# A change to a kernel

A Trainium2 kernel in raw Bass. Each change is traced through the code before it is run; then its result is given, and at the end why.

## The inputs

From the reference program:

~~~python
kernel_name = 'mk_xattn_ffn_d1_seqx_r8_6cf414'
~~~

The reference program's inputs, by name, type and shape:

~~~text
x: float32 [2, 512, 128]
ctx_1024: float32 [2, 77, 128]
L0_xattn_Wq: float32 [128, 128]
L0_xattn_bq: float32 [128]
L0_xattn_Wk: float32 [128, 128]
L0_xattn_bk: float32 [128]
L0_xattn_Wv: float32 [128, 128]
L0_xattn_bv: float32 [128]
L0_ffn_gate_w: float32 [128, 8]
L0_ffn_gate_b: float32 [8]
L0_ffn_w1: float32 [8, 128, 512]
L0_ffn_b1: float32 [8, 512]
L0_ffn_w2: float32 [8, 512, 128]
L0_ffn_b2: float32 [8, 128]
~~~

## The kernel

This version passes the check below. Parts that the changes do not touch are left out, as marked.

~~~python
from contextlib import ExitStack
import concourse.bass as bass
from concourse import mybir
F32 = mybir.dt.float32
BF16 = mybir.dt.bfloat16
F16 = mybir.dt.float16
U32 = mybir.dt.uint32
I32 = mybir.dt.int32
ALU = mybir.AluOpType
ACT = mybir.ActivationFunctionType
AX_X = mybir.AxisListType.X
P = 128
EPS = 1e-5
LOG_TINY = -87.33654
BIG = 4096.0
def xattn_moe_kernel(nc, x, ctx_in, Wq, bq, Wk, bk, Wv, bv, gate_w, gate_b, w1, b1, w2, b2, out):
    B, SQ, D = x.shape
    SKV = ctx_in.shape[1]
    E, _, H = w1.shape
    N = B * SQ
    I = SQ // P
    T = B * I
    S = E - 1
    J = S + T
    C = H // P
    SCALE = 1.0 / float(D) ** 0.5
    EXT = D + E
    ROW = EXT + 2
    RING = 8
    LOG_I, LOG_T, LOG_SQ = (n.bit_length() - 1 for n in (I, T, SQ))
    assert D == P and H == C * P and SKV <= P and B == 2 and E == 8 and T == S + 1
    assert (I, T, SQ) == (1 << LOG_I, 1 << LOG_T, 1 << LOG_SQ)
    rows_dram = nc.dram_tensor("token_rows", [N, ROW], F32).ap()
    with ExitStack() as ctx:
        def sb(name, shape, dt=F32):
            return ctx.enter_context(nc.sbuf_tensor(name, shape, dt))
        def sem(name):
            return ctx.enter_context(nc.semaphore(name))
        bank = [ctx.enter_context(nc.psum_tensor(f"bank{i}", [P, 512], F32)) for i in range(8)]
# ... lines 40 to 51 left out
        before = sb("before", [P, P], BF16)
        ones_bf = sb("ones_bf", [P, P], BF16)
# ... lines 54 to 60 stand in the diff
        token = sb("token", [P, T])
        minus_e = sb("minus_e", [P, E + 1])
# ... lines 63 to 70 left out
        xn, xT = sb("xn", [P, B, I, D]), sb("xT", [P, B, I, P])
        p_sb, pn_sb = sb("p_sb", [P, B, I, SKV]), sb("pn_sb", [P, B, I, SKV])
# ... lines 73 to 80 stand in the diff
        gap, second, pick = sb("gap", [P, T]), sb("second", [P, T]), sb("pick", [P, T])
        first_best, weight, weighted = (sb(n, [P, T]) for n in ("first_best", "weight", "weighted"))
        esum, inv_esum = sb("esum", [P, T]), sb("inv_esum", [P, T])
        r3, f3 = sb("r3", [P, T, E]), sb("f3", [P, T, E])
        chosen = sb("chosen", [P, T + 1, E], BF16)
        ntile, first = sb("ntile", [P, E + 1]), sb("first", [P, E + 1])
        cmp8, cmpj = sb("cmp8", [P, E, T]), sb("cmpj", [1, T, E])
        expert_f = sb("expert_f", [1, T])
        table = sb("table", [1, T + 1], I32)
        rtok, lo, hi = sb("rtok", [P, T], I32), sb("lo", [P, T], I32), sb("hi", [P, T], I32)
# ... lines 91 to 108 stand in the diff
        xb2 = sb("xb2", [P, 2, D])
        y_sb = sb("y_sb", [P, J, D])
        x_loaded = [sem(f"x_loaded{b}") for b in range(B)]
        ctx_loaded, wq_loaded, wk_loaded, wv_loaded = (sem(n) for n in (
            "ctx_loaded", "wq_loaded", "wk_loaded", "wv_loaded"))
        bk_loaded, gate_loaded, experts_loaded, b1_loaded = (sem(n) for n in (
# ... lines 115 to 119 left out
        pool_chain, dve_chain = sem("pool_chain"), sem("dve_chain")
        ident_ready, consts_ready, centre_ready, ones_bf_ready, bv_pad_ready, warm_ready = (sem(n) for n in (
# ... lines 122 to 124 left out
        ctxT_ready, wqT_ready, kT_ready, gwc_ready, score_w_ready, vT_ready, v_ready = (sem(n) for n in (
            "ctxT_ready", "wqT_ready", "kT_ready", "gwc_ready", "score_w_ready", "vT_ready", "v_ready"))
        var_ready, rstd_ready, bv_wide_loaded = sem("var_ready"), sem("rstd_ready"), sem("bv_wide_loaded")
        xn_ready, xT_ps, xT_ready = sem("xn_ready"), sem("xT_ps"), sem("xT_ready")
        s_ps, max_ready, p_ready, pT_ps, pT_ready = (sem(n) for n in (
            "s_ps", "max_ready", "p_ready", "pT_ps", "pT_ready"))
# ... lines 131 to 145 stand in the diff
        xs_ready, xsT_ps, xsT_ready, y_ps, y_ready, y_stored = (sem(n) for n in (
            "xs_ready", "xsT_ps", "xsT_ready", "y_ps", "y_ready", "y_stored"))
        xb2_ready = sem("xb2_ready")
# ... lines 149 to 155 stand in the diff
        def s_tile(b, i, n=SKV + E):
            return s_bank[b][:, i * (SKV + E):i * (SKV + E) + n]
        def x1_tile(b, i):
            return bank[4 + 2 * b + i // 2][:, (i % 2) * EXT:(i % 2 + 1) * EXT]
# ... lines 160 to 163 left out
        def w2_of(j, e, c):
            return w2_sb[:, j + 1, c, :] if j < S else w2_sb[:, bass.ds(e, 1), c, :].rearrange("p a d -> p (a d)")
        def b1_of(j, e, c):
            return b1T[:, j + 1, c:c + 1] if j < S else b1T[:, bass.ds(e, 1), c:c + 1].rearrange("p a c -> p (a c)")
        def b2_of(j, e):
            return b2_wide[:, j + 1, :] if j < S else b2_wide[:, bass.ds(e, 1), :].rearrange("p a d -> p (a d)")
        xsT_bank = [bank[6], bank[0]]
# ... lines 171 to 183 stand in the diff
            sp.dma_start(x_sb[:, 0, :, 0:D], x_dram[0]).then_inc(x_loaded[0], 16)
            sp.dma_start(x_sb[:, 1, :, 0:D], x_dram[1]).then_inc(x_loaded[1], 16)
            sp.dma_start(bk_sb[:, :], bk.rearrange("(d a) -> d a", a=1)).then_inc(bk_loaded, 16)
            sp.dma_start(bq_sb[:, :], bq.rearrange("(d a) -> d a", a=1)).then_inc(bq_loaded, 16)
            sp.dma_start(gw_sb[:, :], gate_w).then_inc(gw_loaded, 16)
            sp.dma_start(bv_col[:, :], bv.rearrange("(d a) -> d a", a=1)).then_inc(bv_col_loaded, 16)
            sp.dma_start(bv_wide[:, 0:D], bv.rearrange("(a d) -> a d", a=1).to_broadcast([SKV, D])).then_inc(bv_wide_loaded, 16)
            sp.dma_start(gb_sb[:, :], gate_b.rearrange("(a e) -> a e", a=1).to_broadcast([P, E])).then_inc(gate_loaded, 16)
            sp.dma_start(b1_sb[:, :], b1.rearrange("e (c q) -> (e c) q", q=P)).then_inc(b1_loaded, 16)
            for lo_e, hi_e in ((1, E // 2), (E // 2, E)):
                sp.dma_start(w1_sb[:, lo_e:hi_e], w1[lo_e:hi_e].rearrange("e d h -> d e h")).then_inc(experts_loaded, 16)
                for e in range(lo_e, hi_e):
# ... lines 196 to 207 stand in the diff
            tiles = sp.value_load(table[0:1, T:T + 1], min_val=T, max_val=J)
            def copy_w1(k):
                e = sp.value_load(table[0:1, k:k + 1], min_val=0, max_val=E - 1)
                sp.dma_start(w1_more[:, k, :], w1_sb[:, bass.ds(e, 1), :].rearrange("p a h -> p (a h)")).then_inc(
                    w1_copied[k], 16)
            sp.wait_ge(experts_loaded, 16 * (2 + S))
            sp.wait_ge(expert0_loaded, 32)
# ... lines 215 to 226 left out
        def _(pool):
            made = [0]
            def step(ins):
                made[0] += 1
                ins.then_inc(pool_chain, 1)
# ... lines 232 to 234 left out
            pool.affine_select(out=ident[:, :], in_=ident[:, :], compare_op=ALU.not_equal, fill=1.0, base=0,
                               pattern=[[-1, P]], channel_multiplier=1).then_inc(ident_ready, 1)
            step(pool.memset(centre[:, :], -1.0 / D))
            pool.wait_ge(pool_chain, made[0])
            pool.affine_select(out=centre[:, :], in_=centre[:, :], compare_op=ALU.not_equal, fill=1.0 - 1.0 / D, base=0,
                               pattern=[[-1, P]], channel_multiplier=1).then_inc(centre_ready, 1)
# ... lines 241 to 246 left out
            def inverse_root(src, dst, b, at):
                pool.wait_ge(var_ready, at)
# ... lines 249 to 252 left out
            pool.affine_select(out=before[:, :], in_=before[:, :], compare_op=ALU.is_gt, fill=0.0, base=0,
                               pattern=[[1, P]], channel_multiplier=-1)
# ... lines 255 to 279 stand in the diff
            def scatter(j):
                pool.wait_ge(y_ready, j + 1)
# ... lines 282 to 290 stand in the diff
            pool.wait_ge(dst_ready, 1)
            def gather_ahead(j):
                if landed(j) > 16:
                    pool.wait_ge(gathered[j % RING], landed(j) - 16)
# ... lines 295 to 308 left out
        def _(act):
# ... lines 310 to 342 left out
            act.activation(vT[:, :, :], bank[2][:, 0:B * SKV].rearrange("p (b s) -> p b s", b=B), ACT.Identity,
                           bias=bv_col[:, 0:1]).then_inc(vT_ready, 1)
# ... lines 345 to 354 left out
            evict_pairs(1, pT, pT_bank, SKV, pT_ps, pT_ready)
            for k in range(2 * B):
# ... lines 357 to 377 stand in the diff
            def relu_half(j):
                e = expert_of(act, j)
                act.wait_ge(act_h_ps, j + 1)
# ... lines 381 to 398 stand in the diff
                    copy_xsT(1)
                elif j + 1 < T:
                    copy_xsT(j + 1)
                    relu_half(j)
                elif j + 1 < J:
                    with act.If(tiles <= j + 1):
                        relu_half(j)
                    with act.Else():
                        copy_xsT(j + 1)
                        relu_half(j)
                        step_and_next(j + 1)
# ... lines 410 to 417 stand in the diff
            def step(ins):
                made[0] += 1
                ins.then_inc(dve_chain, 1)
                return made[0]
            def settled(at=None):
                dve.wait_ge(dve_chain, made[0] if at is None else at)
            def over_e(a, n=E):
                return a.unsqueeze(2).to_broadcast([a.shape[0], a.shape[1], n])
            def over_t(a, n=T):
                return a.unsqueeze(1).to_broadcast([a.shape[0], n, a.shape[1]])
            def variance(src, b, stats, mv, varp):
                for i in range(I):
                    last = step(dve.bn_stats(stats[:, b * I + i, :], src(i)))
# ... lines 431 to 474 left out
            def first_stats(k):
                t = 2 * k
                dve.wait_ge(x1_ps, k + 1)
                dve.bn_stats(stats2[:, t, :], x1_tile(t // I, t % I)[:, 0:D])
            def second_stats(k):
                t = 2 * k + 1
                dve.bn_stats(stats2[:, t, :], x1_tile(t // I, t % I)[:, 0:D]).then_inc(stats_ready, 1)
# ... lines 482 to 493 stand in the diff
                means_at = pair_mean(k)
            first_stats(2)
# ... lines 496 to 503 left out
            def normalized_logits(b):
                dve.wait_ge(x1_ready, 2 * (b + 1))
                dve.wait_ge(rstd_ready, B + b + 1)
                ts = slice(b * I, (b + 1) * I)
                return step(dve.tensor_tensor(zr[:, ts, :], rows[:, b, :, D:EXT], over_e(rstd2[:, ts], E), ALU.mult))
            def logits(b, zr_at):
                ts = slice(b * I, (b + 1) * I)
                settled(zr_at)
                return step(dve.tensor_tensor(z[:, ts, :], zr[:, ts, :], over_t(gb_sb[:, :], I), ALU.add))
            def best_of(b, z_at):
                settled(z_at)
                return [step(dve.max(top[:, t, :], z[:, t, :])) for t in range(b * I, (b + 1) * I)]
# ... lines 516 to 531 stand in the diff
            indices(I - 1, best_at[I - 1])
# ... lines 533 to 536 left out
            dve.tensor_tensor(zd[:, :, :], top[:, :, :], over_e(top[:, :, 0], 8), ALU.subtract).then_inc(zd_ready, 1)
            settled()
            step(dve.scalar_tensor_tensor(out=second[:, :], in0=gap[:, :], scalar=LOG_TINY, in1=top_at[:, :, 1],
                                          op0=ALU.is_gt, op1=ALU.mult))
            settled()
            dve.tensor_tensor(pick[:, :], second[:, :], top_at[:, :, 0], ALU.max).then_inc(pick_ready, 1)
# ... lines 543 to 549 stand in the diff
            settled(first_at)
            dve.tensor_tensor(weight[:, :], first_best[:, :], ez[:, :, 1], ALU.max).then_inc(weight_ready, 1)
            settled(esum_at)
            dve.reciprocal(inv_esum[:, :], esum[:, :]).then_inc(esum_ready, 1)
# ... lines 554 to 633 stand in the diff
                dve.wait_ge(dve_h_ps, j + 1)
                for c in range(HALF, C):
                    dve.tensor_scalar(hT[:, j % 2, c], dve_h_bank[j % 2][:, (c - HALF) * P:(c - HALF + 1) * P],
                                      b1_of(j, e, c), 0.0, ALU.add, ALU.max).then_inc(dve_h_ready, 1)
            def add_b2(j):
# ... lines 639 to 662 stand in the diff
                    add_residual(0)
                elif j + 1 < T:
                    scale_rows(j + 1)
                    add_b2(j - 1)
                    add_residual(j - 2)
                    relu_half(j)
                elif j + 1 < J:
                    with dve.If(tiles <= j + 1):
                        finish(j)
                    with dve.Else():
                        scale_rows(j + 1)
                        add_b2(j - 1)
                        add_residual(j - 2)
                        relu_half(j)
                        step_and_next(j + 1)
                else:
                    finish(j)
            def finish(j):
# ... lines 681 to 683 left out
                add_b2(j)
# ... lines 685 to 694 stand in the diff
                for _ in range(n):
                    pe.matmul(to[:, 0:P], ones_bf[:, :], ones_bf[:, :], start=True, stop=True)
# ... lines 697 to 700 left out
            for b in range(B):
                ins = pe.transpose(bank[0][:, b * SKV:(b + 1) * SKV], ctx_sb[:, b, :], ident[0:SKV, 0:SKV])
# ... lines 703 to 780 left out
            rank = bank[2][:, 0:(T + 1) * E]
            pe.matmul(rank, ones_bf[0:1, :], skip0[:, :, :].rearrange("a t e -> a (t e)"), start=True, stop=False,
                      skip_group_check=True)
            for t in range(T):
                pe.matmul(rank[:, (t + 1) * E:], ones_bf[:, :],
                          chosen[:, t, :].unsqueeze(1).to_broadcast([P, T - t, E]),
                          start=False, stop=False, skip_group_check=True)
# ... lines 788 to 810 stand in the diff
                    pe.wait_ge(w1_copied[j - S], 16)
                pe.wait_ge(xsT_ready, j + 1)
                for c in range(C):
                    to, at, done = ((act_h_bank, c, act_h_ps) if c < HALF else (dve_h_bank, c - HALF, dve_h_ps))
# ... lines 815 to 849 stand in the diff
                elif j + 1 < T:
                    layer1(j)
                    turn_x(j + 1)
                    layer2(j - 1)
                elif j + 1 < J:
                    layer1(j)
                    with pe.If(tiles <= j + 1):
                        layer2(j - 1)
                        layer2(j)
                    with pe.Else():
                        turn_x(j + 1)
                        layer2(j - 1)
                        step_and_next(j + 1)
                else:
                    layer1(j)
# ... lines 865 to 874 stand in the diff
    import numpy as _np
# ... lines 876 to 889 left out
~~~

## The check

Each version is built for the chip and then run in the instruction-level simulator with its race detector on. The run must end, and the outputs must be finite and agree with the reference within bounds. A version can fail by a data race, a semaphore race, a deadlock, NaN or inf, wrong values, a read of memory that it has not written, or a refusal by the build. The simulator fills memory that was never written with NaN and refuses most reads of bytes that still belong to an earlier tile. The race detector takes semaphore waits and drains, with what follows from them, as order. Queue order serves between TensorE's matmuls and transposes, except in the row-tile case below; on another engine it does not order a compute instruction's write after an earlier compute instruction's read, whatever the distance. It also counts as data races, when nothing orders them, two engines on one PSUM bank and 32-partition quadrant, reads included; two matmuls from different row tiles of one tiling mode into one bank and quadrant; and two Pool instructions in which different Q7 cores both read or both write the same 16 partitions, the cores being counted from each operand's start partition. A wait on an engine's compute instruction covers its earlier compute instructions. Most reads of SBUF or PSUM bytes last written under another tensor's name are refused, padding included.

## Change 1, to the kernel above

~~~diff
--- before.py
+++ after.py
@@ -54,7 +54,7 @@
         half = sb("half", [P, I])
         lo_iota = sb("lo_iota", [P, P], F16)
         e_iota = sb("e_iota", [P, E])
-        j_iota = sb("j_iota", [P, J])
+        j_iota = sb("j_iota", [P, T])
         j_less_e = sb("j_less_e", [1, T, E])
         thr = sb("thr", [P, T])
         skip0 = sb("skip0", [1, T + 1, E], BF16)
@@ -73,8 +73,7 @@
         nsmax, ssum, sinv = (sb(n, [P, B, I]) for n in ("nsmax", "ssum", "sinv"))
         pT = sb("pT", [SKV, B, I, P])
         rows = sb("rows", [P, B, I, ROW])
-        stats2, mv2, varp2, rstd2 = (sb("stats2", [P, T, 6]), sb("mv2", [P, T, 2]), sb("varp2", [P, T]),
-                                     sb("rstd2", [P, T]))
+        stats2, varp2, rstd2 = sb("stats2", [P, T, 6]), sb("varp2", [P, T]), sb("rstd2", [P, T])
         zr = sb("zr", [P, T, E])
         z, zd, ez = sb("z", [P, T, E]), sb("zd", [P, T, E]), sb("ez", [P, T, E])
         top, top_at = sb("top", [P, T, 8]), sb("top_at", [P, T, 8], U32)
@@ -91,18 +90,17 @@
         ftok, tile_of = sb("ftok", [P, T]), sb("tile_of", [P, T])
         own_tile, from_own = sb("own_tile", [P, T]), sb("from_own", [P, T])
         moved = sb("moved", [P, T])
-        lo_f, away = sb("lo_f", [P, T]), sb("away", [P, T, P], F16)
-        hit = sb("hit", [P, T, 2, J], F16)
+        chosen_token, own_token = sb("chosen_token", [P, T, S], F16), sb("own_token", [P, T, S], F16)
+        own, own_scale = sb("own", [P, T, S]), sb("own_scale", [P, T, 3, S], BF16)
+        hit, hit_token = sb("hit", [P, T, T]), sb("hit_token", [P, T, T], F16)
+        hit_scale = sb("hit_scale", [P, T, 3, T], BF16)
+        scale, scale_part, scale_rest = sb("scale", [P, T]), sb("scale_part", [P, T, 3], BF16), sb("scale_rest", [P, T])
+        slot_scale = sb("slot_scale", [P, J])
         lo_hot = sb("lo_hot", [P, T, P], F16)
         src_row, dst_row = sb("src_row", [P, J], U32), sb("dst_row", [P, J], U32)
-        emptyv = sb("emptyv", [P, J])
-        row_int, part_p, part_b, part_i, part_pb = (sb(n, [P, J], I32) for n in ("row_int", "part_p", "part_b", "part_i", "part_pb"))
-        part_ie = sb("part_ie", [P, J])
+        empty = sb("empty", [P, J])
         b2_wide = sb("b2_wide", [P, E, D])
-        neg_mean, own_scale = sb("neg_mean", [P, T]), sb("own_scale", [P, T])
-        centred = sb("centred", [P, T, D])
-        first_hot = sb("first_hot", [P, T, P])
-        own_mask, home_hot = sb("own_mask", [P, T]), sb("home_hot", [P, T, P])
+        home_hot = sb("home_hot", [P, T, P])
         gat = sb("gat", [P, J, ROW])
         xs, xsT = sb("xs", [P, 2, D]), sb("xsT", [P, 2, P])
         hT = sb("hT", [P, 2, C, P])
@@ -131,15 +129,18 @@
         pn_ready, x1_ps, stats_ready = sem("pn_ready"), sem("x1_ps"), sem("stats_ready")
         xg_ready, x1_ready, zd_ready, ez_ready = (sem(n) for n in ("xg_ready", "x1_ready", "zd_ready", "ez_ready"))
         pick_ready, weight_ready, esum_ready = sem("pick_ready"), sem("weight_ready"), sem("esum_ready")
-        lo_f_ready, away_ready, act_hot_ready = sem("lo_f_ready"), sem("away_ready"), sem("act_hot_ready")
-        lo_ready, pool_hot_ready, means_ready = sem("lo_ready"), sem("pool_hot_ready"), sem("means_ready")
-        chosen_ready, rank_ps, hot_ready, slot_ps = (sem(n) for n in (
-            "chosen_ready", "rank_ps", "hot_ready", "slot_ps"))
-        rows_ready, rows_stored = sem("rows_ready"), sem("rows_stored")
+        lo_ready, dve_hot_ready, pool_hot_ready = sem("lo_ready"), sem("dve_hot_ready"), sem("pool_hot_ready")
+        chosen_ready, rank_ps, chosen_token_ready, scale_ready, parts_ready = (sem(n) for n in (
+            "chosen_ready", "rank_ps", "chosen_token_ready", "scale_ready", "parts_ready"))
+        rows_stored = sem("rows_stored")
+        own_token_ready, own_ps, own_scale_ready, own_scale_ps = (sem(n) for n in (
+            "own_token_ready", "own_ps", "own_scale_ready", "own_scale_ps"))
+        hit_token_ready, late_ps, hit_scale_ready, late_scale_ps = (sem(n) for n in (
+            "hit_token_ready", "late_ps", "hit_scale_ready", "late_scale_ps"))
         src_ready, dst_ready, table_ready = sem("src_ready"), sem("dst_ready"), sem("table_ready")
-        neg_mean_ready, centred_ready, own_scale_ready = sem("neg_mean_ready"), sem("centred_ready"), sem("own_scale_ready")
-        act_first_ready, dve_first_ready = sem("act_first_ready"), sem("dve_first_ready")
-        own_mask_ready, act_home_ready, dve_home_ready = sem("own_mask_ready"), sem("act_home_ready"), sem("dve_home_ready")
+        late_src_ready = sem("late_src_ready")
+        own_ready, act_home_ready, dve_home_ready, home_ps = (sem(n) for n in (
+            "own_ready", "act_home_ready", "dve_home_ready", "home_ps"))
         gathered = [sem(f"gathered{k}") for k in range(RING)]
         w1_copied = [sem(f"w1_copied{k}") for k in range(T)]
         late_stored = [sem(f"late_stored{j}") for j in range(T, J)]
@@ -149,7 +150,7 @@
         act_h_ps, act_h_ready, dve_h_ps, dve_h_ready = (sem(n) for n in (
             "act_h_ps", "act_h_ready", "dve_h_ps", "dve_h_ready"))
         x_dram = x.rearrange("b (p i) d -> b p i d", i=I)
-        rows_store = rows_dram.rearrange("(p t) c -> p t c", t=T)
+        rows_store = rows_dram.rearrange("(b p i) c -> b p (i c)", b=B, i=I)
         out_dram = out.rearrange("b s d -> (b s) d")
         s_bank = [bank[0], bank[1]]
         pT_bank, xT_bank = [[bank[2], bank[0]], [bank[3], bank[1]]], [[bank[6], bank[7]], [bank[4], bank[5]]]
@@ -171,13 +172,14 @@
         act_h_bank, dve_h_bank = [bank[4], bank[2]], [bank[5], bank[3]]
         y_bank = [bank[7], bank[1]]
         HALF = C // 2
-        POOL_HOT, ACT_HOT = 3, 2
-        GATHERED_FIRST = list(range(1, RING))
+        POOL_HOT = 1
         def landed(j):
             return 16 * (j // RING + (1 if j % RING else 0))
-        ACT_FIRST, DVE_FIRST, FIRST_ORDER = (3, 4, 1, 2), (0, 5, 6, 7), (3, 0, 4, 1, 5, 2, 6, 7)
-        ACT_HOME, DVE_HOME, HOME_ORDER, HOME_EARLY = (0, 1, 2, 3), (4, 5, 6, 7), (0, 1, 4, 2, 5, 3, 6, 7), 3
-        WARM_START, WARM_CTX, WARM_WQ, WARM_ROUTER, WARM_RANK = 28, 9, 5, 80, 44
+        ACT_HOME, DVE_HOME, HOME_ORDER = (0, 1, 2, 3, 4, 5), (6, 7), (0, 1, 6, 2, 7, 3, 4, 5)
+        home_bank = bank[7][:, 0:EXT + 1]
+        own_slot, own_slot_scale = bank[3][:, 0:S], bank[3][:, S:4 * S].rearrange("p (k j) -> p k j", k=3)
+        late_slot, late_slot_scale = bank[1][:, 0:T], bank[1][:, T:4 * T].rearrange("p (k j) -> p k j", k=3)
+        WARM_START, WARM_CTX, WARM_WQ, WARM_ROUTER, WARM_RANK, WARM_OWN, WARM_HOME = 28, 9, 5, 80, 28, 6, 8
         block = ctx.enter_context(nc.Block())
         @block.sync
         def _(sp):
@@ -196,12 +198,7 @@
                     sp.dma_start(w2_sb[:, e], w2[e].rearrange("(c p) d -> p c d", p=P)).then_inc(experts_loaded, 16)
             sp.dma_start(b2_wide[:, :, :], b2.rearrange("e d -> (e d)").rearrange("(a f) -> a f", a=1)
                          .to_broadcast([P, E * D])).then_inc(b2_loaded, 16)
-            for b in range(B):
-                sp.wait_ge(x1_ready, 2 * (b + 1))
-                sp.dma_start(rows_store[:, b * I:(b + 1) * I, 0:EXT], rows[:, b, :, 0:EXT]).then_inc(rows_stored, 16)
-            sp.wait_ge(means_ready, B)
-            sp.wait_ge(rows_ready, 1)
-            sp.dma_start(rows_store[:, :, EXT:], rows[:, :, :, EXT:].rearrange("p b i c -> p (b i) c")).then_inc(rows_stored, 16)
+            sp.wait_ge(rows_stored, 16 * B)
             sp.dma_start(w1_sb[:, 0], w1[0]).then_inc(expert0_loaded, 16)
             sp.dma_start(w2_sb[:, 0], w2[0].rearrange("(c p) d -> p c d", p=P)).then_inc(expert0_loaded, 16)
             sp.wait_ge(table_ready, 1)
@@ -255,25 +252,35 @@
             pool.memset(minus_e[:, :], -1.0)
             pool.memset(ntile[:, 0:1], 0.0)
             pool.memset(chosen[:, T, :], 0.0)
-            for tensor, pattern, base, scale in ((lo_iota, [[1, P]], 0, 0), (e_iota, [[1, E]], 0, 0), (j_iota, [[1, J]], 0, 0),
-                                                 (j_less_e, [[1, T], [-1, E]], S - 1, 0), (thr, [[P, T]], P, 0),
-                                                 (token, [[1, T]], 0, T)):
-                at = tensor[:, :, :] if tensor is j_less_e else tensor[:, :]
-                last = pool.iota(at, pattern=pattern, base=base, channel_multiplier=scale,
+            for tensor, pattern, base, step_p in ((lo_iota, [[1, P]], 0, 0), (e_iota, [[1, E]], 0, 0), (j_iota, [[1, T]], S, 0),
+                                                  (j_less_e, [[1, T], [-1, E]], S - 1, 0), (thr, [[P, T]], P, 0),
+                                                  (token, [[SQ, B], [1, I]], 1, I)):
+                at = (tensor[:, :, :] if tensor is j_less_e else
+                      tensor[:, :].rearrange("p (b i) -> p b i", b=B) if tensor is token else tensor[:, :])
+                last = pool.iota(at, pattern=pattern, base=base, channel_multiplier=step_p,
                                  allow_small_or_imprecise_dtypes=True)
             last.then_inc(consts_ready, 1)
             for b in range(B):
                 inverse_root(varp2, rstd2, b, B + b + 1)
+            pool.wait_ge(chosen_ready, 1)
+            pool.tensor_tensor(chosen_token[:, :, :], chosen[:, 0:T, 1:], token[:, :].unsqueeze(2).to_broadcast([P, T, S]),
+                               ALU.mult).then_inc(chosen_token_ready, 1)
             pool.wait_ge(weight_ready, 1)
             step(pool.tensor_tensor(weighted[:, :], weight[:, :], rstd2[:, :], ALU.mult))
             pool.wait_ge(pool_chain, made[0])
             pool.wait_ge(esum_ready, 1)
-            pool.tensor_tensor(rows[:, :, :, EXT + 1], weighted[:, :].rearrange("p (b i) -> p b i", b=B),
-                               inv_esum[:, :].rearrange("p (b i) -> p b i", b=B), ALU.mult).then_inc(rows_ready, 1)
+            pool.tensor_tensor(scale[:, :], weighted[:, :], inv_esum[:, :], ALU.mult).then_inc(scale_ready, 1)
+            pool.wait_ge(scale_ready, 1)
+            step(pool.tensor_copy(scale_part[:, :, 0], scale[:, :]))
             pool.wait_ge(lo_ready, 1)
             for t in range(T - POOL_HOT, T):
                 ins = pool.tensor_scalar(lo_hot[:, t, :], lo_iota[:, :], lo[:, t:t + 1], None, ALU.is_equal)
             ins.then_inc(pool_hot_ready, 1)
+            pool.wait_ge(pool_chain, made[0])
+            step(pool.tensor_tensor(scale_part[:, :, 1], scale[:, :], scale_part[:, :, 0], ALU.subtract))
+            step(pool.tensor_tensor(scale_rest[:, :], scale[:, :], scale_part[:, :, 0], ALU.subtract))
+            pool.wait_ge(pool_chain, made[0])
+            pool.tensor_tensor(scale_part[:, :, 2], scale_rest[:, :], scale_part[:, :, 1], ALU.subtract).then_inc(parts_ready, 1)
             def gather(j):
                 pool.indirect_dma_start(gat[:, j, :], None, rows_dram,
                                         bass.IndirectOffsetOnAxis(src_row[:, j:j + 1], 0)).then_inc(gathered[j % RING], 16)
@@ -282,9 +289,12 @@
                 pool.indirect_dma_start(out_dram, bass.IndirectOffsetOnAxis(dst_row[:, j:j + 1], 0), y_sb[:, j, :], None,
                                         bounds_check=N - 1, oob_is_err=False).then_inc(
                                             y_stored if j < T else late_stored[j - T], 16)
-            pool.wait_ge(rows_stored, 16 * (B + 1))
+            pool.wait_ge(rows_stored, 16 * B)
             pool.wait_ge(src_ready, 1)
-            for j in GATHERED_FIRST:
+            for j in range(1, S):
+                gather(j)
+            pool.wait_ge(late_src_ready, 1)
+            for j in range(S, RING):
                 gather(j)
             pool.wait_ge(table_ready, 1)
             tiles = pool.value_load(table[0:1, T:T + 1], min_val=T, max_val=J)
@@ -357,21 +367,12 @@
                 act.wait_ge(stats_ready, k + 1)
                 act.copy(rows[:, k // 2, k % 2 * 2:k % 2 * 2 + 2, 0:EXT],
                          bank[4 + k][:, 0:2 * EXT].rearrange("p (i d) -> p i d", i=2)).then_inc(x1_ready, 1)
-            act.wait_ge(neg_mean_ready, 1)
-            for t in range(T):
-                act.wait_ge(x1_ready, t // 2 + 1)
-                act.activation(centred[:, t, :], rows[:, t // I, t % I, 0:D], ACT.Identity,
-                               bias=neg_mean[:, t:t + 1]).then_inc(centred_ready, 1)
+            for b in range(B):
+                act.wait_ge(x1_ready, 2 * (b + 1))
+                act.wait_ge(var_ready, B + b + 1)
+                act.dma_start(rows_store[b], rows[:, b].rearrange("p i c -> p (i c)")).then_inc(rows_stored, 16)
             act.wait_ge(zd_ready, 1)
             act.activation(ez[:, :, :], zd[:, :, :], ACT.Exp).then_inc(ez_ready, 1)
-            act.wait_ge(consts_ready, 1)
-            act.wait_ge(lo_f_ready, 1)
-            mine = range(T - POOL_HOT - ACT_HOT, T - POOL_HOT)
-            for t in mine:
-                act.activation(away[:, t, :], lo_iota[:, :], ACT.Abs, bias=lo_f[:, t:t + 1], scale=-1.0).then_inc(away_ready, 1)
-            for k, t in enumerate(mine):
-                act.wait_ge(away_ready, k + 1)
-                act.activation(lo_hot[:, t, :], away[:, t, :], ACT.Relu, bias=1.0, scale=-1.0).then_inc(act_hot_ready, 1)
             def copy_xsT(j):
                 act.wait_ge(xsT_ps, j + 1)
                 act.copy(xsT[:, j % 2], xsT_bank[j % 2][:, 0:P]).then_inc(xsT_ready, 1)
@@ -381,18 +382,11 @@
                 for c in range(HALF):
                     act.activation(hT[:, j % 2, c], act_h_bank[j % 2][:, c * P:(c + 1) * P], ACT.Relu,
                                    bias=b1_of(j, e, c)).then_inc(act_h_ready, 1)
-            act.wait_ge(own_scale_ready, 1)
-            act.wait_ge(act_hot_ready, ACT_HOT)
-            for t in ACT_FIRST:
-                if t not in mine:
-                    act.wait_ge(hot_ready, 1)
-                act.mul(first_hot[:, t, :], lo_hot[:, t, :], own_scale[:, t:t + 1]).then_inc(act_first_ready, 1)
-            act.wait_ge(own_mask_ready, 1)
+            act.wait_ge(own_ready, 1)
+            act.wait_ge(dve_hot_ready, 1)
             act.wait_ge(pool_hot_ready, 1)
             for t in ACT_HOME:
-                act.mul(home_hot[:, t, :], lo_hot[:, t, :], own_mask[:, t:t + 1]).then_inc(act_home_ready, 1)
-            act.wait_ge(table_ready, 1)
-            tiles = act.value_load(table[0:1, T:T + 1], min_val=T, max_val=J)
+                act.mul(home_hot[:, t, :], lo_hot[:, t, :], own[:, t, 0:1]).then_inc(act_home_ready, 1)
             def step_and_next(j):
                 if j == 0:
                     relu_half(0)
@@ -410,8 +404,11 @@
                 else:
                     relu_half(j)
             copy_xsT(0)
-            for j in range(T):
+            for j in range(S):
                 step_and_next(j)
+            act.wait_ge(table_ready, 1)
+            tiles = act.value_load(table[0:1, T:T + 1], min_val=T, max_val=J)
+            step_and_next(S)
         @block.vector
         def _(dve):
             made = [0]
@@ -482,12 +479,12 @@
             def pair_mean(k):
                 dve.wait_ge(stats_ready, k + 1)
                 for t in (2 * k, 2 * k + 1):
-                    at = step(dve.bn_aggr(mv2[:, t, :], stats2[:, t, :]))
+                    at = step(dve.bn_aggr(rows[:, t // I, t % I, EXT:], stats2[:, t, :]))
                 return at
             def batch_variance(b, means_at):
                 settled(means_at)
                 ts = slice(b * I, (b + 1) * I)
-                dve.tensor_scalar(varp2[:, ts], mv2[:, ts, 1], EPS, None, ALU.add).then_inc(var_ready, 1)
+                dve.tensor_scalar(varp2[:, ts], rows[:, b, :, EXT + 1], EPS, None, ALU.add).then_inc(var_ready, 1)
             for k in range(2):
                 first_stats(k)
                 second_stats(k)
@@ -516,16 +513,11 @@
             def indices(t, top_ready_at):
                 settled(top_ready_at)
                 return step(dve.max_index(top_at[:, t, :], top[:, t, :], z[:, t, :]))
-            def keep_means(b):
-                dve.tensor_copy(rows[:, b, :, EXT], mv2[:, b * I:(b + 1) * I, 0]).then_inc(means_ready, 1)
             zr_at = normalized_logits(0)
-            dve.tensor_scalar(neg_mean[:, :], mv2[:, :, 0], -1.0, None, ALU.mult).then_inc(neg_mean_ready, 1)
             z_at = logits(0, zr_at)
-            keep_means(0)
             best_at = best_of(0, z_at)
             for i in range(I - 2):
                 indices(i, best_at[i])
-            keep_means(1)
             zr_at = normalized_logits(1)
             indices(I - 2, best_at[I - 2])
             z_at = logits(1, zr_at)
@@ -543,7 +535,6 @@
             dve.wait_ge(pick_ready, 1)
             dve.tensor_tensor(chosen[:, 0:T, :], over_t(e_iota[:, :]), over_e(pick[:, :]),
                               ALU.is_equal).then_inc(chosen_ready, 1)
-            step(dve.tensor_scalar(own_tile[:, :], pick[:, :], -1.0, None, ALU.add))
             first_at = step(dve.tensor_tensor(first_best[:, :], second[:, :], top_at[:, :, 0], ALU.is_le))
             dve.wait_ge(ez_ready, 1)
             esum_at = step(dve.tensor_reduce(esum[:, :], ez[:, :, :], AX_X, ALU.add))
@@ -554,80 +545,86 @@
             rank = bank[2][:, 0:(T + 1) * E].rearrange("p (t e) -> p t e", e=E)
             dve.wait_ge(rank_ps, 1)
             step(dve.tensor_tensor(r3[:, :, :], rank[:, 0:T, :], chosen[:, 0:T, :], ALU.mult))
-            step(dve.tensor_tensor(cmp8[:, :, :], over_e(rank[:, T, :], T), over_t(thr[:, :], E), ALU.is_gt))
-            settled(made[0] - 1)
+            settled()
             with nc.allow_low_precision("ranks are whole numbers below 2**24"):
-                step(dve.tensor_reduce(rtok[:, :], r3[:, :, :], AX_X, ALU.add))
-            settled(made[0] - 1)
-            step(dve.tensor_reduce(ntile[:, 1:], cmp8[:, :, :], AX_X, ALU.add))
-            settled(made[0] - 1)
+                rtok_at = step(dve.tensor_reduce(rtok[:, :], r3[:, :, :], AX_X, ALU.add))
+            settled(rtok_at)
             dve.tensor_single_scalar(lo[:, :], rtok[:, :], P - 1, ALU.bitwise_and).then_inc(lo_ready, 1)
+            dve.wait_ge(chosen_token_ready, 1)
+            dve.scalar_tensor_tensor(out=own_token[:, :, :], in0=over_e(rtok[:, :], S), scalar=float(P), in1=chosen_token[:, :, :],
+                                     op0=ALU.is_lt, op1=ALU.mult).then_inc(own_token_ready, 1)
+            dve.wait_ge(lo_ready, 1)
+            for t in range(T - POOL_HOT):
+                ins = dve.tensor_scalar(lo_hot[:, t, :], lo_iota[:, :], lo[:, t:t + 1], None, ALU.is_equal)
+            ins.then_inc(dve_hot_ready, 1)
+            dve.scalar_tensor_tensor(out=own[:, :, :], in0=over_e(rtok[:, :], S), scalar=float(P), in1=chosen[:, 0:T, 1:],
+                                     op0=ALU.is_lt, op1=ALU.mult).then_inc(own_ready, 1)
+            dve.wait_ge(own_ps, 1)
+            dve.tensor_scalar(src_row[:, 0:S], own_slot, -1.0, 0.0, ALU.add, ALU.max).then_inc(src_ready, 1)
+            dve.wait_ge(parts_ready, 1)
+            dve.wait_ge(own_ready, 1)
+            dve.tensor_tensor(own_scale[:, :, :, :], own[:, :, :].unsqueeze(2).to_broadcast([P, T, 3, S]),
+                              scale_part[:, :, :].unsqueeze(3).to_broadcast([P, T, 3, S]), ALU.mult).then_inc(own_scale_ready, 1)
+            empty_at = step(dve.tensor_scalar(empty[:, 0:S], own_slot, 0.0, BIG, ALU.is_equal, ALU.mult))
+            settled(empty_at)
+            step(dve.scalar_tensor_tensor(out=dst_row[:, 0:S], in0=own_slot, scalar=-1.0, in1=empty[:, 0:S],
+                                          op0=ALU.add, op1=ALU.add))
+            dve.wait_ge(dve_hot_ready, 1)
+            dve.wait_ge(pool_hot_ready, 1)
+            for t in DVE_HOME:
+                dve.tensor_scalar(home_hot[:, t, :], lo_hot[:, t, :], own[:, t, 0:1], None, ALU.mult).then_inc(dve_home_ready, 1)
+            cmp_at = step(dve.tensor_tensor(cmp8[:, :, :], over_e(rank[:, T, :], T), over_t(thr[:, :], E), ALU.is_gt))
             hi_at = step(dve.tensor_single_scalar(hi[:, :], rtok[:, :], P.bit_length() - 1, ALU.arith_shift_right))
-            settled(made[0] - 1)
+            own_tile_at = step(dve.tensor_scalar(own_tile[:, :], pick[:, :], -1.0, None, ALU.add))
+            settled(cmp_at)
+            ntile_at = step(dve.tensor_reduce(ntile[:, 1:], cmp8[:, :, :], AX_X, ALU.add))
+            settled(own_tile_at)
+            from_at = step(dve.tensor_tensor(from_own[:, :], own_tile[:, :], hi[:, :], ALU.add))
+            settled(ntile_at)
             first_at = step(dve.tensor_tensor_scan(first[:, :], minus_e[:, :], ntile[:, :], float(E), ALU.add, ALU.add))
-            settled(hi_at)
-            dve.wait_ge(lo_ready, 1)
-            dve.tensor_copy(lo_f[:, :], lo[:, :]).then_inc(lo_f_ready, 1)
-            step(dve.tensor_tensor(from_own[:, :], own_tile[:, :], hi[:, :], ALU.add))
+            dve.wait_ge(own_scale_ps, 1)
+            own_sum_at = step(dve.tensor_reduce(slot_scale[:, 0:S], own_slot_scale.rearrange("p k j -> p j k"), AX_X, ALU.add))
             settled(first_at)
             f3_at = step(dve.tensor_tensor(f3[:, :, :], chosen[:, 0:T, :], over_t(first[:, 0:E]), ALU.mult))
-            settled(hi_at)
-            dve.wait_ge(lo_ready, 1)
-            for t in range(T - POOL_HOT - ACT_HOT):
-                if t == 1:
-                    settled(f3_at)
-                    ftok_at = step(dve.tensor_reduce(ftok[:, :], f3[:, :, :], AX_X, ALU.add))
-                if t == 2:
-                    settled(ftok_at)
-                    moved_at = step(dve.scalar_tensor_tensor(out=moved[:, :], in0=hi[:, :], scalar=0.0, in1=ftok[:, :],
-                                                             op0=ALU.is_gt, op1=ALU.mult))
-                step(dve.tensor_scalar(lo_hot[:, t, :], lo_iota[:, :], lo[:, t:t + 1], None, ALU.is_equal))
-            settled(moved_at)
-            tile_at = step(dve.tensor_tensor(tile_of[:, :], from_own[:, :], moved[:, :], ALU.add))
-            settled(tile_at)
-            step(dve.tensor_tensor(hit[:, :, 1, :], over_e(tile_of[:, :], J), over_t(j_iota[:, :]), ALU.is_equal))
-            dve.wait_ge(rows_ready, 1)
-            dve.scalar_tensor_tensor(out=own_scale[:, :], in0=tile_of[:, :], scalar=0.0,
-                                     in1=rows[:, :, :, EXT + 1].rearrange("p b i -> p (b i)"),
-                                     op0=ALU.is_equal, op1=ALU.mult).then_inc(own_scale_ready, 1)
-            settled()
-            dve.tensor_tensor(hit[:, :, 0, :], hit[:, :, 1, :], over_e(token[:, :], J), ALU.mult).then_inc(hot_ready, 1)
-            cmpj_at = step(dve.tensor_tensor(cmpj[:, :, :], over_t(first[0:1, 1:]), j_less_e[:, :, :], ALU.is_le))
-            dve.tensor_scalar(own_mask[:, :], tile_of[:, :], 0.0, None, ALU.is_equal).then_inc(own_mask_ready, 1)
-            def scale_one_hot(t):
-                dve.tensor_scalar(first_hot[:, t, :], lo_hot[:, t, :], own_scale[:, t:t + 1], None, ALU.mult).then_inc(
-                    dve_first_ready, 1)
-            dve.wait_ge(own_scale_ready, 1)
-            scale_one_hot(DVE_FIRST[0])
-            dve.wait_ge(slot_ps, 1)
-            dve.tensor_copy(src_row[:, :], bank[3][:, 0:J]).then_inc(src_ready, 1)
-            dve.wait_ge(pool_hot_ready, 1)
-            for t in DVE_FIRST[1:]:
-                scale_one_hot(t)
-            row_at = step(dve.tensor_copy(row_int[:, :], bank[3][:, 0:J]))
-            step(dve.tensor_scalar(emptyv[:, :], bank[3][:, J:2 * J], -BIG, BIG, ALU.mult, ALU.add))
-            settled(cmpj_at)
-            step(dve.tensor_reduce(expert_f[:, :], cmpj[:, :, :], AX_X, ALU.add))
-            step(dve.tensor_scalar(table[:, T:T + 1], first[0:1, E:E + 1], float(E), None, ALU.add))
-            settled(made[0] - 1)
-            dve.tensor_scalar(table[:, 0:T], expert_f[:, :], float(E - 1), None, ALU.min).then_inc(table_ready, 1)
-            settled(row_at)
-            step(dve.tensor_scalar(part_p[:, :], row_int[:, :], LOG_T, LOG_I, ALU.arith_shift_right, ALU.arith_shift_left))
-            step(dve.tensor_scalar(part_b[:, :], row_int[:, :], I, LOG_SQ - LOG_I, ALU.bitwise_and, ALU.arith_shift_left))
-            step(dve.tensor_single_scalar(part_i[:, :], row_int[:, :], I - 1, ALU.bitwise_and))
-            settled(made[0] - 1)
-            step(dve.tensor_tensor(part_pb[:, :], part_p[:, :], part_b[:, :], ALU.add))
-            settled(made[0] - 1)
-            step(dve.tensor_tensor(part_ie[:, :], part_i[:, :], emptyv[:, :], ALU.add))
-            settled()
-            dve.tensor_tensor(dst_row[:, :], part_pb[:, :], part_ie[:, :], ALU.add).then_inc(dst_ready, 1)
-            dve.wait_ge(own_mask_ready, 1)
-            for t in DVE_HOME:
-                dve.tensor_scalar(home_hot[:, t, :], lo_hot[:, t, :], own_mask[:, t:t + 1], None, ALU.mult).then_inc(
-                    dve_home_ready, 1)
+            settled(f3_at)
+            ftok_at = step(dve.tensor_reduce(ftok[:, :], f3[:, :, :], AX_X, ALU.add))
+            settled(ftok_at)
+            moved_at = step(dve.scalar_tensor_tensor(out=moved[:, :], in0=hi[:, :], scalar=0.0, in1=ftok[:, :],
+                                                     op0=ALU.is_gt, op1=ALU.mult))
+            def home_rows():
+                dve.wait_ge(home_ps, 1)
+                settled(own_sum_at)
+                dve.tensor_scalar(xs[:, 0], home_bank[:, 0:D], home_bank[:, EXT:EXT + 1], slot_scale[:, 0:1], ALU.subtract,
+                                  ALU.mult).then_inc(xs_ready, 1)
+            def late_hits():
+                settled(moved_at)
+                tile_at = step(dve.tensor_tensor(tile_of[:, :], from_own[:, :], moved[:, :], ALU.add))
+                settled(tile_at)
+                hit_at = step(dve.tensor_tensor(hit[:, :, :], over_e(tile_of[:, :], T), over_t(j_iota[:, :]), ALU.is_equal))
+                settled(hit_at)
+                dve.tensor_tensor(hit_token[:, :, :], hit[:, :, :], over_e(token[:, :], T), ALU.mult).then_inc(hit_token_ready, 1)
+            def late_rows():
+                dve.wait_ge(late_ps, 1)
+                dve.tensor_scalar(src_row[:, S:], late_slot, -1.0, 0.0, ALU.add, ALU.max).then_inc(late_src_ready, 1)
+                dve.tensor_tensor(hit_scale[:, :, :, :], hit[:, :, :].unsqueeze(2).to_broadcast([P, T, 3, T]),
+                                  scale_part[:, :, :].unsqueeze(3).to_broadcast([P, T, 3, T]), ALU.mult).then_inc(hit_scale_ready, 1)
+            def late_goals():
+                dve.wait_ge(late_scale_ps, 1)
+                empty_at = step(dve.tensor_scalar(empty[:, S:], late_slot, 0.0, BIG, ALU.is_equal, ALU.mult))
+                step(dve.tensor_reduce(slot_scale[:, S:], late_slot_scale.rearrange("p k j -> p j k"), AX_X, ALU.add))
+                settled(empty_at)
+                dve.scalar_tensor_tensor(out=dst_row[:, S:], in0=late_slot, scalar=-1.0, in1=empty[:, S:],
+                                         op0=ALU.add, op1=ALU.add).then_inc(dst_ready, 1)
+            def late_table():
+                step(dve.tensor_tensor(cmpj[:, :, :], over_t(first[0:1, 1:]), j_less_e[:, :, :], ALU.is_le))
+                tiles_at = step(dve.tensor_scalar(table[:, T:T + 1], first[0:1, E:E + 1], float(E), None, ALU.add))
+                settled(tiles_at - 1)
+                expert_at = step(dve.tensor_reduce(expert_f[:, :], cmpj[:, :, :], AX_X, ALU.add))
+                settled(expert_at)
+                dve.tensor_scalar(table[:, 0:T], expert_f[:, :], float(E - 1), None, ALU.min).then_inc(table_ready, 1)
             def scale_rows(j):
                 dve.wait_ge(gathered[j % RING], landed(j))
-                dve.tensor_scalar(xs[:, j % 2], gat[:, j, 0:D], gat[:, j, EXT:EXT + 1], gat[:, j, EXT + 1:EXT + 2], ALU.subtract,
+                dve.tensor_scalar(xs[:, j % 2], gat[:, j, 0:D], gat[:, j, EXT:EXT + 1], slot_scale[:, j:j + 1], ALU.subtract,
                                   ALU.mult).then_inc(xs_ready, 1)
             def relu_half(j):
                 e = expert_of(dve, j)
@@ -639,24 +636,23 @@
                 e = expert_of(dve, j)
                 if j >= 2:
                     dve.wait_ge(y_ready, j - 1)
-                dve.tensor_tensor(xb2[:, j % 2], gat[:, j, 0:D], b2_of(j, e), ALU.add).then_inc(xb2_ready, 1)
+                dve.tensor_tensor(xb2[:, j % 2], home_bank[:, 0:D] if j == 0 else gat[:, j, 0:D], b2_of(j, e), ALU.add).then_inc(xb2_ready, 1)
             def add_residual(j):
-                if j == 0:
-                    dve.wait_ge(y_ps, 1)
-                    dve.tensor_tensor(y_sb[:, 0, :], y_bank[0][:, 0:D], b2_of(0, None), ALU.add).then_inc(y_ready, 1)
-                    return
-                dve.wait_ge(xb2_ready, j)
+                dve.wait_ge(xb2_ready, j + 1)
                 dve.wait_ge(y_ps, j + 1)
                 dve.tensor_tensor(y_sb[:, j, :], y_bank[j % 2][:, 0:D], xb2[:, j % 2], ALU.add).then_inc(y_ready, 1)
             def step_and_next(j):
                 if j == 0:
                     scale_rows(1)
                     relu_half(0)
+                    late_rows()
                 elif j == 1:
                     scale_rows(2)
+                    late_goals()
                     dve.wait_ge(xsT_ps, 2)
                     scale_rows(3)
                     relu_half(1)
+                    late_table()
                 elif j == 2:
                     relu_half(2)
                     add_b2(1)
@@ -685,10 +681,14 @@
                 add_residual(j - 1)
                 add_residual(j)
             dve.wait_ge(b2_loaded, 16)
+            home_rows()
+            add_b2(0)
+            late_hits()
+            for j in range(S):
+                step_and_next(j)
             dve.wait_ge(table_ready, 1)
             tiles = dve.value_load(table[0:1, T:T + 1], min_val=T, max_val=J)
-            for j in range(T):
-                step_and_next(j)
+            step_and_next(S)
         @block.tensor
         def _(pe):
             def keep_warm(n, to):
@@ -788,23 +788,32 @@
             pe.matmul(rank, before[:, :], chosen[:, :, :].rearrange("p t e -> p (t e)"), start=False, stop=True,
                       skip_group_check=True).then_inc(rank_ps, 1)
             keep_warm(WARM_RANK, bank[0])
-            pe.wait_ge(hot_ready, 1)
+            pe.wait_ge(own_token_ready, 1)
+            pe.wait_ge(dve_hot_ready, 1)
             pe.wait_ge(pool_hot_ready, 1)
-            pe.wait_ge(act_hot_ready, ACT_HOT)
             for t in range(T):
-                ins = pe.matmul(bank[3][:, 0:2 * J], lo_hot[:, t, :], hit[:, t].rearrange("p a j -> p (a j)"),
-                                start=t == 0, stop=t == T - 1)
-            ins.then_inc(slot_ps, 1)
-            pe.wait_ge(centred_ready, T)
-            for k, t in enumerate(FIRST_ORDER):
-                if t in ACT_FIRST:
-                    pe.wait_ge(act_first_ready, ACT_FIRST.index(t) + 1)
-                else:
-                    pe.wait_ge(dve_first_ready, DVE_FIRST.index(t) + 1)
-                ins = pe.matmul(xsT_bank[0][:, 0:P], centred[:, t, :], first_hot[:, t, :], start=k == 0, stop=k == T - 1)
-            ins.then_inc(xsT_ps, 1)
+                ins = pe.matmul(own_slot, lo_hot[:, t, :], own_token[:, t], start=t == 0, stop=t == T - 1)
+            ins.then_inc(own_ps, 1)
+            keep_warm(WARM_OWN, bank[0])
+            def bring_home(part):
+                for t in part:
+                    if t in ACT_HOME:
+                        pe.wait_ge(act_home_ready, ACT_HOME.index(t) + 1)
+                    else:
+                        pe.wait_ge(dve_home_ready, DVE_HOME.index(t) + 1)
+                    ins = pe.matmul(home_bank, home_hot[:, t, :], rows[:, t // I, t % I, 0:EXT + 1],
+                                    start=t == HOME_ORDER[0], stop=t == HOME_ORDER[-1])
+                return ins
+            bring_home(HOME_ORDER[:2])
+            pe.wait_ge(own_scale_ready, 1)
+            for t in range(T):
+                ins = pe.matmul(own_slot_scale.rearrange("p k j -> p (k j)"), lo_hot[:, t, :],
+                                own_scale[:, t].rearrange("p k j -> p (k j)"), start=t == 0, stop=t == T - 1)
+            ins.then_inc(own_scale_ps, 1)
+            bring_home(HOME_ORDER[2:]).then_inc(home_ps, 1)
+            keep_warm(WARM_HOME, bank[0])
             def turn_x(j):
-                pe.wait_ge(xs_ready, j)
+                pe.wait_ge(xs_ready, j + 1)
                 pe.transpose(xsT_bank[j % 2][:, 0:P], xs[:, j % 2], ident[:, :]).then_inc(xsT_ps, 1)
             def layer1(j):
                 if j >= S:
@@ -815,35 +824,43 @@
                     ins = pe.matmul(to[j % 2][:, at * P:(at + 1) * P], w1_of(j, c), xsT[:, j % 2], start=True, stop=True)
                     if c in (HALF - 1, C - 1):
                         ins.then_inc(done, 1)
-            def bring_home(part):
-                for t in part:
-                    if t in ACT_HOME:
-                        pe.wait_ge(act_home_ready, ACT_HOME.index(t) + 1)
-                    else:
-                        pe.wait_ge(dve_home_ready, DVE_HOME.index(t) + 1)
-                    pe.matmul(y_bank[0][:, 0:D], home_hot[:, t, :], rows[:, t // I, t % I, 0:D],
-                              start=t == HOME_ORDER[0], stop=False)
+            def late_slots():
+                pe.wait_ge(hit_token_ready, 1)
+                for t in range(T):
+                    ins = pe.matmul(late_slot, lo_hot[:, t, :], hit_token[:, t], start=t == 0, stop=t == T - 1)
+                ins.then_inc(late_ps, 1)
+            def late_scales():
+                pe.wait_ge(hit_scale_ready, 1)
+                for t in range(T):
+                    ins = pe.matmul(late_slot_scale.rearrange("p k j -> p (k j)"), lo_hot[:, t, :],
+                                    hit_scale[:, t].rearrange("p k j -> p (k j)"), start=t == 0, stop=t == T - 1)
+                ins.then_inc(late_scale_ps, 1)
             def layer2(j):
                 e = expert_of(pe, j)
                 if j == S:
                     pe.wait_ge(expert0_loaded, 32)
-                if j >= 2:
+                if j == 0:
+                    pe.wait_ge(xb2_ready, 1)
+                elif j == 1:
+                    pe.wait_ge(dst_ready, 1)
+                else:
                     pe.wait_ge(y_ready, j - 1)
                 for c in range(C):
                     if c < HALF:
                         pe.wait_ge(act_h_ready, HALF * j + c + 1)
                     else:
                         pe.wait_ge(dve_h_ready, (C - HALF) * j + c - HALF + 1)
-                    ins = pe.matmul(y_bank[j % 2][:, 0:D], hT[:, j % 2, c], w2_of(j, e, c), start=j > 0 and c == 0, stop=c == C - 1)
+                    ins = pe.matmul(y_bank[j % 2][:, 0:D], hT[:, j % 2, c], w2_of(j, e, c), start=c == 0, stop=c == C - 1)
                     if j == 0 and c == HALF - 1:
                         turn_x(1)
                 ins.then_inc(y_ps, 1)
             def step_and_next(j):
                 if j == 0:
-                    bring_home(HOME_ORDER[:HOME_EARLY])
+                    turn_x(0)
                     layer1(0)
-                    bring_home(HOME_ORDER[HOME_EARLY:])
+                    late_slots()
                     layer2(0)
+                    late_scales()
                 elif j == 1:
                     turn_x(2)
                     layer1(1)
@@ -865,10 +882,11 @@
                     layer2(j - 1)
                     layer2(j)
             pe.wait_ge(experts_loaded, 16 * (2 + S))
+            for j in range(S):
+                step_and_next(j)
             pe.wait_ge(table_ready, 1)
             tiles = pe.value_load(table[0:1, T:T + 1], min_val=T, max_val=J)
-            for j in range(T):
-                step_and_next(j)
+            step_and_next(S)
 _INS = ['x', 'ctx_1024', 'L0_xattn_Wq', 'L0_xattn_bq', 'L0_xattn_Wk', 'L0_xattn_bk', 'L0_xattn_Wv', 'L0_xattn_bv',
         'L0_ffn_gate_w', 'L0_ffn_gate_b', 'L0_ffn_w1', 'L0_ffn_b1', 'L0_ffn_w2', 'L0_ffn_b2']
 def kernel(**inputs):
~~~

### Trace

1. The diff, in order.
 - `j_iota` becomes [P, T]. `mv2` goes, and means and variances now sit in `rows[..., EXT:]`. `away`, `centred`, `first_hot` and the part tensors go. `own_token`, `own`, `own_scale`, `hit_token`, `hit_scale`, `scale_part` and `slot_scale` come in.
 - Semaphores: new `own_ps`, `own_scale_ready`, `own_scale_ps`, `late_ps`, `late_scale_ps`, `home_ps`, `parts_ready`, `late_src_ready`.
 - `rows_store` is laid out "b p (i c)".
 - PSUM names: `home_bank` in bank 7, `own_slot` and `own_slot_scale` in bank 3, `late_slot` and `late_slot_scale` in bank 1.
 - SP loses the row stores and ACT issues them. Pool makes `chosen_token`, `scale` and its three bf16 parts. ACT loses its one-hots and makes six `home_hot`.
 - DVE gets the own and late slot paths. PE gets own slots, own scales, late slots and late scales, and its home rows move ahead of the steps. The `tiles` loads move to before `step_and_next(S)`.

2. Sizes: E=8, S=7, T=8, J=15, B=2, I=4, SQ=512, EXT=136, ROW=138. Token iota `[[SQ, B], [1, I]]`, base 1, multiplier 4 gives 512b+4p+i+1, from 1 to 1024. fp16 holds these exactly. The row store puts token (b,p,i) at 512b+4p+i, so `own_slot - 1` is the row. An empty slot gives -1, clamped to 0 for source, and -1+4096=4095 for destination, beyond N-1=1023, so it is dropped.

3. Row stores on ACT. Are the mean columns ready? `act.wait_ge(var_ready, B + b + 1)` follows `batch_variance`, which itself settles on the `bn_aggr` steps of that batch. The copied columns are covered by `x1_ready` 2(b+1). Two DMAs share `rows_stored`, but SP and Pool wait only for the full 32, so no partial count is taken as one store's completion.

4. Pool scale parts: `step(copy)` into part 0, then a `pool_chain` wait, parts 1 and rest, another wait, then part 2 with `parts_ready`. The reads of `scale` follow `pool.wait_ge(scale_ready, 1)`. Pool touches only SBUF here.

5. DVE hot path. `own_token` needs `rtok` (settled) and `chosen_token_ready`. `lo_hot` for t=0..6 is DVE's, t=7 is Pool's, and PE waits for both before the slot matmuls. These write bank 3 columns 0..6, last one incrementing `own_ps`.

6. Bank 3, from `own_ps` up to the reduce of `own_slot_scale`, on both engines. DVE in code order:
 - `dve.wait_ge(own_ps, 1)`, then `src_row[:, 0:S]` from `own_slot`: a read of bank 3.
 - waits on `parts_ready` and `own_ready`, then `own_scale`, `.then_inc(own_scale_ready, 1)`: SBUF only.
 - `empty_at = step(dve.tensor_scalar(empty[:, 0:S], own_slot, ...))`: a read of bank 3.
 - `settled(empty_at)`, then `dst_row[:, 0:S]` with `in0=own_slot`: a read of bank 3.
 - much later `dve.wait_ge(own_scale_ps, 1)` and the reduce of `own_slot_scale`.
 PE: `bring_home(HOME_ORDER[:2])`, `pe.wait_ge(own_scale_ready, 1)`, then eight matmuls to `own_slot_scale`, which is `bank[3][:, S:4 * S]`, columns 7..27 of the same bank on all 128 partitions.

7. Does anything order the `empty` and `dst_row` reads against those eight writes? The write side needs only `own_scale_ready`, which fires when `own_scale` completes, before `empty` has been issued or finished. It covers the `src_row` read, not the two later ones. On the read side, DVE's only waits after that increment are on its own `dve_chain`; `own_scale_ps` is not waited on until after the reads. The two home matmuls ahead wait on `act_home_ready` 1 and 2, which ACT raises after `own_ready` and hot waits; those precede the reads as well. So neither side holds the other.

8. Could disjoint columns save it? The columns 0..6 and 7..27 share one 2 KiB bank and all four quadrants. The Trainium skill's page on PSUM (Partial Sum Buffer) says a TensorE write and a VectorE read in one bank and quadrant collide whatever the address. The check counts that as a data race. In time they also fall together: the matmuls become ready just as `empty` issues.

9. The late pair, for contrast. `late_rows` reads `late_slot` before `hit_scale` raises `hit_scale_ready`, and `late_goals` begins with `dve.wait_ge(late_scale_ps, 1)` before it reads bank 1 again. `layer2(1)`, which reuses bank 1, waits for `dst_ready`. This pair is ordered both ways; the own pair is not.

10. Does the second group's `start=True` spoil slot data? By the same skill page, `first_mm` clears bits and not data, so `own_slot` stays readable and values are right.

11. Bank 7. Home matmuls accumulate 0:137; `home_rows` and `add_b2(0)` read after `home_ps`, and `layer2(0)` waits on `xb2_ready` 1, which covers both reads. Bank 3 as `dve_h_bank[1]`: `layer1(1)` needs `xsT_ready` 2, hence `xs_ready` 2, raised after the own reads.

12. Deadlock. DVE trip 0: `scale_rows(1)` needs `gathered[1]`, which needs `src_ready` and rows 32, both earlier. `late_rows` needs `late_ps`, which PE issues after `layer1(0)`, itself needing only `xsT_ready` 1. `late_goals` needs `late_scale_ps`, which PE reaches after `layer2(0)`; that needs `dve_h_ready` from `relu_half(0)`, `xb2_ready` 1 and `xs_ready` 2, all done by then. PE's `layer2(1)` needs `dst_ready` from `late_goals`. `scale_rows(7)` needs `late_src_ready`, raised on trip 0. Table follows in trip 1, and every engine loads `tiles` only before trip 7. No cycle appears.

13. Build legality. `own_slot_scale` matmuls pair fp16 `lo_hot` with bf16 `own_scale`, both 2-byte; the Trainium skill does not say that this mix is refused. SBUF mostly shrinks: `centred`, `first_hot` and fp16 `away` alone free about 10 KiB per partition. New reductions write fp32, or sit in the low-precision block.

14. Weighing: values, counts and waits otherwise hold. The standing fault is bank 3: DVE's `empty` and `dst_row` reads of `own_slot` against PE's `own_slot_scale` matmuls, unordered on every schedule. A data race through a PSUM bank conflict is to be expected; the remaining doubt is the mixed 16-bit matmul at build.

Verdict before the run: it fails with a data race (chance of passing: 5 in 100).

### Result

The version failed with a data race.

~~~text
PsumBankConflict: PSUM bank conflict (core 0): PE WRITE(bank3) and the earlier DVE READ(bank3) both use PSUM bank 3, partitions 0-31, and nothing orders them: the earlier instruction is DVE instruction #101 and engine PE is only synchronized with DVE instructions through #100.
Prior Instruction I-1203 : DVE TensorScalarPtr out=[dt.float32@empty_set:[[15, 128], [1, 7]]] in=[dt.float32@bank3_set:[[512, 128], [1, 7]], 0, 4096] op0=AluOpType.is_equal reverse0=False op1=AluOpType.mult reverse1=False apply_transpose=False is_tensor_scalar_addr=False is_scalar_tensor_tensor=False is_tensor_tensor_scan=False negate_second_output=False  update:S[dve_chain]++1
Current Instruction I-2482 :  PE Matmult wait:S[own_scale_ready]>=1 out=[dt.float32@bank3_set+7:[[512, 128], [1, 21]]] in=[dt.bfloat16@own_scale_set:[[168, 128], [1, 21]], dt.float16@lo_hot_set:[[1024, 128], [1, 128]]] start_tensor_calc=True stop_tensor_calc=False tile_size=(128, 128) tile_position=(0, 0) 
~~~

## Trying a fix

Step 7 found this fault: DVE #101 is the `empty` read of `own_slot`, while `own_scale_ready` carries PE only through #100, `own_scale`. The `dst_row` read behind #101 is equally exposed. Both reads have to precede the increment that releases PE's bank 3 write.

~~~diff
--- before.py
+++ after.py
@@ -562,12 +562,12 @@
             dve.wait_ge(own_ps, 1)
             dve.tensor_scalar(src_row[:, 0:S], own_slot, -1.0, 0.0, ALU.add, ALU.max).then_inc(src_ready, 1)
+            empty_at = step(dve.tensor_scalar(empty[:, 0:S], own_slot, 0.0, BIG, ALU.is_equal, ALU.mult))
+            settled(empty_at)
+            step(dve.scalar_tensor_tensor(out=dst_row[:, 0:S], in0=own_slot, scalar=-1.0, in1=empty[:, 0:S],
+                                          op0=ALU.add, op1=ALU.add))
             dve.wait_ge(parts_ready, 1)
             dve.wait_ge(own_ready, 1)
             dve.tensor_tensor(own_scale[:, :, :, :], own[:, :, :].unsqueeze(2).to_broadcast([P, T, 3, S]),
                               scale_part[:, :, :].unsqueeze(3).to_broadcast([P, T, 3, S]), ALU.mult).then_inc(own_scale_ready, 1)
-            empty_at = step(dve.tensor_scalar(empty[:, 0:S], own_slot, 0.0, BIG, ALU.is_equal, ALU.mult))
-            settled(empty_at)
-            step(dve.scalar_tensor_tensor(out=dst_row[:, 0:S], in0=own_slot, scalar=-1.0, in1=empty[:, 0:S],
-                                          op0=ALU.add, op1=ALU.add))
             dve.wait_ge(dve_hot_ready, 1)
             dve.wait_ge(pool_hot_ready, 1)
~~~

`own_scale` now follows all three reads of `own_slot`, so PE's wait on `own_scale_ready` covers them before it writes columns 7 to 27. No count, size or value changes, and the moved reads wait only on `own_ps` and `dve_chain`, so no cycle arises. The late pair in bank 1 is already ordered. What remains is a second fault that the stopped run hid, perhaps among the reused banks or the left-out lines. Chance of passing: 86 in 100.

The patched version passed the check.

The pass confirms that running `own_scale` after the `empty` and `dst_row` reads closes the bank 3 conflict, and that no second fault of the kinds checked stood behind it; the patched version was not run on a chip. The patch cures the fault. It gives up the overlap of those two reads with PE's `own_slot_scale` matmuls, which is the overlap that raced. The sentence "Both reads have to precede the increment" in the try is stricter than the rule: the reads could also be ordered after the matmuls, behind `dve.wait_ge(own_scale_ps, 1)`, as `late_goals` does with `late_scale_ps`. That order was not run for the own pair.

## Why change 1 failed

The deciding rule, in the check and on the Trainium skill's page on PSUM, is bank and quadrant, whatever the columns. In the earlier kernel one matmul group filled `bank[3][:, 0:2 * J]`, and `slot_ps` followed its last matmul, before any DVE read. No later group wrote that bank while those reads were still due.

By that page, overlap on a chip raises `PSUM_COLLISION` and mostly corrupts the read, so `empty` could go wrong. Not run on a chip.

The trace in hindsight. The forecast was right. Step 7 decided it, and step 8 supplied the bank and quadrant rule. Step 12 says "every engine loads `tiles` only before trip 7". That is false: Pool and SP have no `step_and_next` trips. Pool loads it after gathers 1 to 7, and SP before its `copy_w1` work. The finding of no cycle stands, and the patched version bears it out. Step 1 lists `own_scale` among the tensors that come in and `own_scale_ready` among the new semaphores. That is false as well: the diff removes an `own_scale` of [P, T] and an `own_scale_ready`, so both names existed before and are only put to a new use. Nothing in the verdict rests on this. The doubt in step 13 about fp16 with bf16 is settled: the message shows that matmul built with `dt.bfloat16` and `dt.float16`. The slot values, late pair and bank 7 reuse are supported by the pass.

To carry over. When one PSUM result is split into two matmul groups in the same bank, list every read of the first result and check that each one, not just the first, is ordered with the second group's writes. Either the second group's wait covers the read, or the read waits for the second group's last matmul. Disjoint columns in the same quadrants do not help.
